# A change to a kernel

A Trainium2 kernel in raw Bass for eight cores. Each change is traced through the code before it is run; then its result is given, and at the end why.

## The inputs

The reference program's inputs, by name, type and shape, before any split over the cores:

~~~text
L0_attn_x: float32 [8, 4096, 1024]
L0_attn_bv_q: float32 [16, 64]
L0_attn_bv_k: float32 [16, 64]
L0_attn_bv_v: float32 [16, 64]
L0_ffn_w_gate: int32 [3072, 1024]
L0_ffn_w_up: int32 [3072, 1024]
L0_ffn_w_down: int32 [1024, 3072]
L1_attn_W_qkv: float32 [1024, 3072]
L1_attn_b_qkv: float32 [3072]
L1_attn_ln_w: float32 [1024]
L1_attn_ln_b: float32 [1024]
L1_ffn_packed_weight: int32 [262144]
L1_ffn_weight_scale: float32 [1]
L1_ffn_bias: float32 [1024]
~~~

## The kernel

This version passes the check below. Parts that the changes do not touch are left out, as marked.

~~~python
import numpy as np
import concourse.bass as bass
import concourse.mybir as mybir
import concourse.bass_utils as bass_utils
from contextlib import ExitStack
F32 = mybir.dt.float32
BF16 = mybir.dt.bfloat16
I32 = mybir.dt.int32
AF = mybir.ActivationFunctionType
ALU = mybir.AluOpType
AX = mybir.AxisListType
T = 4096
D = 1024
NB = 8
NH = 24
EPS = 1e-5
NF = 3
BANKS = 7
LOADS = 60
L_WD, L_QK, L_V, L_WT = 24, 48, 52, 56
TILES = 44
LAST = NB - 1
LEAD = 0.06
AHEAD = (0.06,)*8
CHUNKS = 8
ATS = 6
GROUP = 1
WRING = 5
JOBS = 8
SW = (128, 256, 384, 384, 256, 128)
SO = (0, 128, 384, 768, 1152, 1408)
BANDS = [(j, 128 * max(j - 2, 0), SW[j]) for j in range(6)]
HALVES = [(0, 0, 128), (1, 0, 256), (2, 0, 256), (3, 128, 128), (2, 256, 128), (3, 256, 256),
          (4, 256, 256), (5, 384, 128)]
def attention_visits(b):
# ... lines 36 to 44 left out
    def sums(group):
        items = [("av", b, first + 4 * j + k) for j in group for k in range(4)]
        if (group[-1] + 1) % (b + 1) == 0:
            items.append(("oe", b, group[-1] // (b + 1)))
        return items, 0.2 + 0.9 * len(group)
    for r in range(4 * n):
        c, p = divmod(2 * r, n)
        items, time = [], 0.0
        if r in due:
            items, time = sums(due[r])
        behind = 6 if b else 4
        if 2 * r > behind and (2 * r - behind) % n == 0:
            items.append(("ot", b, (2 * r - behind) // n - 1))
            time += 0.5
        if r == 0 and b < 2:
            items.append(("qs", b, 0))
        if p == n - 2 and (c < 7 or 0 < b < LAST):
            items.append(("qs", b, c + 1) if c < 7 else ("qs", b + 1, 0))
        g = first + 2 * r
        both = width(p) + width(p + 1)
        items += [("qk", b, g), ("qk", b, g + 1)]
        if r == 0 and b > 1:
            items.append(("ot", b - 1, 7))
        out.append((time + 0.1 + 0.23 * both, 0.4 + 0.8 * both, items))
    last = sums(due[4 * n + 1])[0] + ([("ot", b, 7)] if b in (0, LAST) else [])
    return out + [(0.0, 0.0, [("ot", b, 6)] + last if n == 4 else last)]
def attention_items(b):
    return [(scored / 2, item) if item[0] == "qk" else (0.0, item)
            for _, scored, items in attention_visits(b) for item in items]
def norm_items(stage, b):
    a, f, t = "a" + stage, "b" + stage, "t" + stage
    order = [(a, 0), (a, 1), (f, 0), (a, 2), (f, 1), (t, 0), (a, 3), (f, 2), (t, 1), (f, 3), (t, 2),
             (t, 3)]
    return [(1.2, (kind, b, i)) for kind, i in order]
def dense_items(b):
    out = []
    for h in range(NH):
        out += [(1.8, ("g", b, h)), (1.8, ("u", b, h))]
    if b == LAST:
        return out
    beside = dict(enumerate((("a2", 0), ("a2", 1), ("b2", 0), ("b2", 1), ("t2", 0), ("t2", 1)), 14))
    for n in range(24):
        out.append((1.8, ("y", b, n)))
        if n in beside:
            kind, i = beside[n]
            out.append((0.2, (kind, b, i)))
    for kind, i in (("a2", 2), ("a2", 3), ("b2", 2), ("b2", 3), ("t2", 2), ("t2", 3)):
        out.append((1.4, (kind, b, i)))
    out += [(1.8, ("q", b, o)) for o in range(8)]
    out.append((1.8, ("r", b, 0)))
    out += [(1.8, ("v", b, i)) for i in range(8)]
    js = range(6) if b else range(2, 6)
    out += [(0.9, ("s", b, j)) for j in js]
    return out
def last_items():
    b = LAST
    half = lambda g: ([("q", b, 8 * g + o) for o in range(8)] + [("r", b, g)])
    v = lambda i: [("v", b, i), ("v", b, 4 + i)]
    values = lambda g: [("v", b, 4 * h + 2 * g + k) for h in (0, 1) for k in (0, 1)]
    sums = lambda i: [("o", b, 2 * i), ("o", b, 2 * i + 1), ("ap", b, i)]
    chain = lambda i: [("bp", b, i), ("a3", b, i), ("b3", b, i), ("c3", b, i)]
    turn = lambda i: [("t3", b, i)]
    rows = lambda i: [("z", b, i), ("z", b, 4 + i), ("st", b, i)]
    y = lambda lo, hi: [("y", b, n) for n in range(lo, hi)]
    norm = lambda i: [("a2", b, i), ("a2", b, i + 1), ("b2", b, i), ("b2", b, i + 1)]
    t2 = lambda i: [("t2", b, i), ("t2", b, i + 1)]
    s = lambda *js: [("s", b, j) for j in js]
    return (y(0, 13) + norm(0) + y(13, 16) + t2(0) + half(0) + s(0, 1, 2) + v(0) + sums(0)
            + y(16, 20) + chain(0) + y(20, 24) + norm(2) + v(1) + s(3) + sums(1) + turn(0) + rows(0) + t2(2) + half(1) + chain(1)
            + s(4, 5, 6) + v(2) + sums(2) + turn(1) + s(7) + v(3) + sums(3) + [("bp", b, 2)] + rows(1) + [("a3", b, 2), ("bp", b, 3), ("b3", b, 2), ("c3", b, 2), ("a3", b, 3)]
            + turn(2) + [("b3", b, 3), ("c3", b, 3)] + rows(2) + turn(3) + rows(3))
def late_items(b):
    out = []
    for s in range(8):
        if s < 4:
            out += [(1.0, ("o", b, 2 * s)), (1.0, ("o", b, 2 * s + 1))]
        if 2 <= s < 6:
            out.append((1.5, ("b3", b, s - 2)))
        if 3 <= s < 7:
            out.append((1.0, ("t3", b, s - 3)))
        if 1 <= s < 5:
            out.append((1.5, ("bp", b, s - 1)))
        if 2 <= s < 6:
            out.append((1.0, ("c3", b, s - 2)))
        if 1 <= s < 5:
            out.append((1.5, ("a3", b, s - 1)))
        if s < 4:
            out.append((1.0, ("ap", b, s)))
        if 3 <= s < 7:
            out.append((1.0, ("z", b, s - 3)))
    for i in range(4):
        out += [(1.0, ("z", b, 4 + i)), (0.0, ("st", b, i))]
    return out
def prep_items(b):
    out = [("xl", b, i) for i in range(4)] if b != 1 else []
    for kind, i in (("pa", 0), ("pa", 1), ("pb", 0), ("pa", 2), ("pb", 1), ("pt", 0), ("pa", 3),
                    ("pb", 2), ("pt", 1), ("pb", 3), ("pt", 2), ("pt", 3)):
        out.append((kind, b, i))
    return out + [("ks", b, 0)]
def merged(*streams):
    return [item for _, item in merged_at(*streams)]
def merged_at(*streams):
    out = []
    for s, (lo, hi, items) in enumerate(streams):
        total, done = sum(cost for cost, _ in items) or 1.0, 0.0
        for n, (cost, item) in enumerate(items):
            out.append((lo + (hi - lo) * done / total, s, n, item))
            done += cost
    return [(at, item) for at, *_, item in sorted(out)]
def tensor_time(kind, b, i):
    if kind in ("a1", "b1", "t1") or kind in ("a2", "b2", "t2") and i > 1:
        return 1.0
    if kind == "s":
        return 9 * (BANDS if b < LAST else HALVES)[i][2] / 2300
    if kind in ("q", "r") and b == LAST:
        return 0.9
    if kind == "ot":
        return 0.5
    return {"pt": 0.5, "t1": 0.5, "t2": 0.5, "t3": 0.5, "pr": 1.8, "pc": 4.0, "g": 1.8, "u": 1.8,
            "y": 1.8, "q": 1.8, "r": 1.8, "v": 1.8, "o": 0.65, "z": 1.8}.get(kind, 0.0)
def placed(rest, visits):
    total = sum(tensor_time(*item) for item in rest)
    after = list(zip(visits, visits[1:]))
    gaps = lambda pace: [max(0.0, pace * one[1] - two[0]) for one, two in after]
    low, high = 0.0, 1000.0
    for _ in range(60):
        pace = (low + high) / 2
        low, high = (pace, high) if sum(gaps(pace)) < total else (low, pace)
    out, due, time = [], 0.0, 0.0
    rest = [(item, tensor_time(*item)) for item in rest]
    for (_, _, items), gap in zip(visits, gaps(pace) + [0.0]):
        while rest:
            item, cost = rest[0]
            whole = item[0] not in SPLIT or cost < tensor_time(*item)
            if time + cost * (0.5 if whole else 0.75) < due:
                time += cost
                out.append(rest.pop(0)[0])
            elif not whole and time + cost / 4 < due:
                time += cost / 2
                out.append(("h" + item[0], *item[1:]))
                rest[0] = (item, cost / 2)
            else:
                break
        out += items
        due += gap
    return out + [item for item, _ in rest]
def order():
    spread = lambda items: [(1.0, i) for i in items]
    product = [(1.8, ("pr", 0, n)) for n in range(16)] + [(4.0, ("pc", 0, 0))]
    seq = prep_items(0)[:4] + [("fa", 0, 0)] + prep_items(0)[4:]
    seq += [("w0", 0, 0), ("rc", 0, 0)] + [("wx", 0, n) for n in range(6)]
    seq += merged((0.0, 1.0, attention_items(0)), (0.9, 1.7, product), (1.001, 1.5, norm_items("1", 0)),
                  (1.3, 1.75, spread(prep_items(1))))
    streams = [(1.03, 1.35, spread([("wx", 0, n) for n in range(6, 12)])),
               (1.12, 1.28, spread([("tu", 0, i) for i in range(2)])),
               (1.46, 1.54, spread([("tu", 0, i) for i in range(2, 4)]))]
    for b in range(NB):
        if b > 1:
            start = b - AHEAD[b - 1]
            streams.append((start - 0.45, start - 0.12, spread(prep_items(b))))
        if b:
            streams.append((b + 1 - LEAD + 0.002, b + 1.002, norm_items("1", b)))
        streams.append((b + 1, b + 2 if b < LAST else b + 1.57, dense_items(b)))
        streams.append((b + 2, b + (2.36 if b < LAST - 1 else 2.5), late_items(b) if b < LAST else spread(last_items())))
    rest = merged_at(*streams)
    for b in range(1, NB):
        lo, hi = 1.12 if b == 1 else b - AHEAD[b - 1], b + 1 - AHEAD[b]
        part = [item for at, item in rest if lo <= at < hi]
        seq += [item for at, item in rest if at < lo] if b == 1 else []
        seq += placed(part, attention_visits(b))
    return seq + [item for at, item in rest if at >= hi]
USES_BANK = ("pt", "ot", "pr", "pc", "t1", "g", "u", "t2", "q", "r", "v", "s", "o", "t3", "z")
SPLIT = ("g", "u", "y", "q", "v", "z")
HALF = tuple("h" + kind for kind in SPLIT)
NORMS = ("pa", "a1", "a2", "ap", "a3")
def loads_of(kind, b, i):
    if kind in ("g", "u"):
        return [LOADS * b + i]
    if b == LAST and kind == "q" and i > 7:
        return [LOADS * NB + (i - 8) // 2]
    if b == LAST and kind in ("v", "z") and i % 4:
        first = LOADS * NB + (4 if i % 4 == 1 else 8) + 8 * (kind == "z") + 2 * (i // 4)
        return [first, first + 1]
    if kind == "q":
        return [LOADS * b + L_QK + i // 2]
    if kind == "y":
        return [LOADS * b + L_WD + i]
    if kind in ("v", "z"):
        first = {"v": L_V + 2 * (i // 4), "z": L_WT + 2 * (i // 4)}[kind]
        return [LOADS * b + first, LOADS * b + first + 1]
    return []
class Use:
    def __init__(self, bank, turn):
        self.bank, self.turn, self.number = bank, turn, None
class Load:
    def __init__(self, which):
        self.which, self.slot, self.before, self.turn, self.last = which, None, None, 0, None
        self.stored = 0
        n = which % LOADS
        if which >= LOADS * NB:
            n = n % 4 + (L_QK if n < 4 else L_V if n < 12 else L_WT)
        self.n = n
        self.tile = (n if n < L_WD else L_WD + (n - L_WD) % 12 if n < L_QK else
                     None if n < L_V else n - 16)
        b = which // LOADS
        last = 1 + n % 2 if n < L_WD else 0
        again = n >= L_WT or L_WD <= n < L_V
        self.converts = b <= last and not again
        self.stores = b == last and not again
class Plan:
    def __init__(self):
        base = order()
        self.step, self.unit_end = [], []
        for b in range(NB):
            for c in range(8):
                for p in range(4 * b + 4):
                    self.step.append((b, c, p))
                self.unit_end.append(len(self.step) - 1)
        nchunks = len(self.step) // 4
        self.use, self.job, self.load = {}, {}, {}
        place = {item: n for n, item in enumerate(base)}
        left, turns, held, n = [-1] * BANKS, [0] * BANKS, [], 0
        scored = max(place[item] for item in base if item[0] == "qk")
        self.slice = {}
        def take(item):
            banks = BANKS if item[1] == LAST and place[item[0:3]] > scored + 8 else NF
            bank = min((k for k in range(banks) if k not in held), key=lambda k: left[k])
            self.use[item] = Use(bank, turns[bank])
            left[bank], turns[bank] = place[item[0:3]], turns[bank] + 1
            return bank
        for item in base:
            kind, b, i = item
            if kind in HALF and kind != "hy":
                assert not held
                take((kind[1:], b, i))
            if kind in USES_BANK:
                if item not in self.use:
                    take(item)
                self.use[item].number = n
                n += 1
            if kind in ("y", "hy") and i % 6 == 0 and not held:
                held = [take(("y", b, i, 0))]
                held.append(take(("y", b, i, 1)))
            if kind == "hy" and i % 6 == 5:
                self.use["y", b, i - 5, 0].number, n = n, n + 1
            if kind == "y":
                if i % 6 == 5:
                    first, second = (self.use["y", b, i - 5, k] for k in (0, 1))
                    if first.number is None:
                        first.number, n = n, n + 1
                    second.number = n
                    for k in (0, 1):
                        left[held[k]] = place[item]
                    held = []
                self.slice[item] = n
                n += 1
            if item[0] in NORMS:
                self.job[item] = len(self.job)
            for one in loads_of(*item):
                self.load.setdefault(one, Load(one)).last = item
        free = [None] * WRING
        turns = {}
        for one in self.load.values():
            one.slot = min(range(WRING), key=lambda s: -1 if free[s] is None else place[free[s].last])
            one.before, free[one.slot] = free[one.slot], one
            turns[one.slot, one.converts] = one.turn = turns.get((one.slot, one.converts), 0) + 1
            if one.stores:
                turns[one.slot] = one.stored = turns.get(one.slot, 0) + 1
        for b in range(NB - 1):
            assert all(place["c3", b, k] < place["u", b + 1, 4 * u] for k, u in enumerate((2, 4, 5)))
            assert b > NB - 4 or place["ks", b + 2, 0] < place["o", b, 6] < place["c3", b, 3] < place["pt", b + 3, 0]
            assert place["o", b, 7] < place["u", b + 1, 13]
            assert place["v", b, 7] < place["t3", b, 0] < place["z", b, 7] < place["t2", b + 1, 0]
            assert place["u", b, NH - 1] < place["t1", b + 1, 0]
        jobs = list(self.job)
        for n in range(JOBS, len(jobs)):
            kind, b, i = jobs[n - JOBS]
            kind = {"pa": "pb", "ap": "bp"}.get(kind, "b" + kind[1])
            assert place[kind, b, i] < place[jobs[n]]
        self.converted = {one.tile: one for one in self.load.values() if one.stores}
        todo = list(self.load.values())
        self.seq = []
        chunk, summed, stored, at = CHUNKS, -1, -1, -1
        for item in base:
            if item[0] == "w0":
                while todo[0].before is None:
                    self.seq.append(("wl", 0, todo.pop(0).which))
# ... lines 332 to 340 left out
            while (chunk < nchunks and self.step[4 * chunk][0] <= stored
                   and (chunk < 2 * CHUNKS or summed >= 4 * (chunk - CHUNKS) + 3)):
                self.seq.append(("cl", 0, chunk))
                chunk += 1
            while todo and todo[0].before and at >= place[todo[0].before.last]:
                self.seq.append(("wl", 0, todo.pop(0).which))
    def t_use(self, k):
        return self.use["t" + "12"[k // 4 % 2], k // 8, k % 4].number
class Prog:
    def __init__(self, nc, es):
        self.nc, self.es, self.plan = nc, es, Plan()
        ein = lambda name, shape, dt: nc.dram_tensor(name, shape, dt, kind="ExternalInput").ap()
        mid = lambda name, shape, dt: nc.dram_tensor(name, shape, dt, kind="Internal").ap()
        self.XIN = ein("XIN", [T, D], F32)
        self.XOUT = nc.dram_tensor("XOUT", [T, D], F32, kind="ExternalOutput").ap()
# ... lines 356 to 360 left out
        self.pk = ein("pk", [128, 2048], I32)
        cols = dict(bvq=8, bvk=8, bvv=8, bq=8, bk=8, wsc=1, bv=D, lnw=D, lnb=D, bias=D)
        self.ncols = 6
        self.cin = {n: ein(n, [128, w], F32) for n, w in cols.items()}
# ... lines 365 to 367 left out
        sb = lambda name, shape, dt: es.enter_context(nc.sbuf_tensor(name, shape, dt))
# ... lines 369 to 373 left out
        self.half = sb("half", [128, 1], F32)
        self.b2 = [sb(f"b2{n}", [128, 8, 2], BF16) for n in "qk"]
        self.cq = sb("cq", [128, 8], F32)
        self.wtk = sb("wtk", [128, 8], BF16)
# ... lines 378 to 399 left out
        self.kl = sb("kl", [128, 8, 6 * 128], BF16)
# ... lines 401 to 405 left out
        kl = self.kl.ap().rearrange("p c k -> p (c k)")
# ... lines 407 to 410 left out
        klf = self.kl.ap().rearrange("p c k -> p (c k)")
        self.wk_at = [self.h[:, n * 2048:(n + 1) * 2048] for n in range(4)]
        self.wq_at = [vl[:, n * 2048:(n + 1) * 2048] for n in range(3)] + [klf[:, 4096:6144]]
        self.st6 = [sb(f"st6{i}", [128, 12], F32) for i in range(JOBS)]
        self.mv = [sb(f"mv{i}", [128, 2], F32) for i in range(JOBS)]
# ... lines 416 to 422 left out
        ps = lambda name, shape, dt: es.enter_context(nc.psum_tensor(name, shape, dt))
        self.S = [ps(f"S{i}", [128, 2, 512], F32) for i in range(2)]
        self.O = ps("O", [128, 512], F32)
        self.F = [ps(f"F{i}", [128, 512], F32) for i in range(NF)]
        self.Fb = [f.bitcast(BF16)[:] for f in self.F]
        for S in self.S:
# ... lines 429 to 431 left out
        sem = lambda n: es.enter_context(nc.semaphore(n))
        self.ld, self.io, self.msk, self.sgn, self.scl = map(sem, "ld io msk sgn scl".split())
        self.ldr = sem("ldr")
        self.al, self.b2d, self.pcd, self.pce = map(sem, "al b2d pcd pce".split())
        self.ast = sem("ast")
        self.tun, self.tst = sem("tun"), [sem(f"tst{i}") for i in range(2)]
# ... lines 438 to 445 left out
        self.kvs, self.ost = sem("kvs"), sem("ost")
        self.pf = sem("pf")
        self.fr = [sem(f"fr{i}") for i in range(BANKS)]
        self.qs, self.qk, self.sa, self.mk, self.av, self.oe = map(sem, "qs qk sa mk av oe".split())
# ... lines 450 to 453 left out
    def values(self, b):
        return self.vkl if b == 1 else self.vst[:]
    def keys_stored(self, e, b):
        e.wait_ge(*((self.kss, 16 * (b + 1)) if b < 2 else (self.kvs, 16 * (b - 1))))
    def values_stored(self, e, b):
        e.wait_ge(*((self.vst0, 16 * (b + 1)) if b < 2 else (self.kvt, 16 * (b - 1))))
    def keys(self, b):
        return self.hk if b == 1 else self.kst[:] if b else self.fq[:]
    def banded(self, b, i):
        return [(j, SO[j] + 128 * (i - max(j - 2, 0))) for j in (i, i + 1, i + 2) if b or j > 1]
    def masked(self, b, s0, n):
        if b == LAST:
            return self.fq[:].rearrange("p c k -> p (c k)")[:, s0:s0 + n]
        return self.h[:, 6656 + s0:6656 + s0 + n]
    def centred(self, n):
        if n // 4 == LAST:
            row = self.x[(LAST + 1) % 3]
            return row[:, n % 4, :], row.bitcast(I32)[:, n % 4, :]
        if n % 4 == 3:
            kst = self.kst[:].rearrange("p c k -> p (c k)")
            return kst.bitcast(F32)[:, 0:1024], kst.bitcast(I32)[:, 0:1024]
        z0 = (2048, 4096, 5120)[n % 4]
        return self.hf[:, z0:z0 + 1024], self.hi[:, z0:z0 + 1024]
def wait(e, sem, value):
    if value > 0:
        e.wait_ge(sem, value)
def wait_free(e, G, u):
    wait(e, G.fr[u.bank], u.turn)
def wait_freed(e, G, item):
    u = G.plan.use[item]
    e.wait_ge(G.fr[u.bank], u.turn + 1)
def wait_filled(e, G, item):
    number = G.plan.slice[item] if item[0] == "y" else G.plan.use[item].number
    e.wait_ge(G.pf, number + 1)
def wait_weights(e, G, load):
    one = G.plan.load[load]
    e.wait_ge((G.wc if one.converts else G.wl)[one.slot], 16 * one.turn)
def wait_slot(e, G, one):
    if one.before is not None:
        wait_filled(e, G, one.before.last)
        if one.before.stores:
            e.wait_ge(G.wst[one.slot], 16 * one.before.stored)
def sync_program(G, e):
    P = G.plan
    back, names = set(), list(G.cin)
    for kind, b, i in P.seq:
# ... lines 500 to 513 left out
        elif kind == "ks" and b > 1:
            for n in range(4):
                wait_freed(e, G, ("pt", b, n))
            e.dma_start(out=G.kvd[:, b, :, 0:512].rearrange("c p k -> p c k"),
                        in_=G.keys(b)).then_inc(G.kvs, 16)
# ... lines 519 to 526 left out
        elif kind == "tu":
            e.wait_ge(G.tun, 8 * (i + 1))
            e.dma_start(out=G.wb[TILES - 4 + i], in_=G.unpacked[i % 2]).then_inc(G.tst[i % 2], 16)
        elif kind == "pr" and i == 15:
            for n in range(16):
                wait_freed(e, G, ("pr", 0, n))
            for m in range(4):
                e.dma_start(out=G.ad[m], in_=G.aout[:, 2 * m:2 * m + 2].rearrange("p t n j -> p (t n j)")
# ... lines 535 to 565 left out
def gpsimd_program(G, e):
    P = G.plan
    def rstd(item):
        J = P.job[item]
        e.wait_ge(G.la, J + 1)
        e.tensor_tensor(out=G.rs[J % JOBS][:], in0=G.ve[J % JOBS][:], in1=G.half[:],
                        op=ALU.pow).then_inc(G.lp, 1)
    def convert(one):
        wait_slot(e, G, one)
        n = one.tile
        src = G.wgu[n] if n < 24 else G.wv[n - 36]
        e.dma_start(out=G.w[one.slot][:], in_=src).then_inc(G.wc[one.slot], 16)
# ... lines 578 to 581 left out
    for item in P.seq:
        kind, b, i = item
        if kind in NORMS:
            rstd(item)
        elif kind == "b2":
            if b == 0 and i == 0:
                e.wait_ge(G.ldr, 80)
# ... lines 589 to 597 left out
        elif kind == "fa":
            for n in range(4):
                e.wait_ge(G.xl[n], 16)
            for n in range(4):
                e.dma_start(out=G.wk_at[n], in_=G.wkt[n]).then_inc(G.al, 16)
                e.dma_start(out=G.wq_at[n], in_=G.wqt[n]).then_inc(G.al, 16)
            for n in range(4):
                e.dma_start(out=G.x[1][:, n, :], in_=G.XIN[(4 + n) * 128:(5 + n) * 128, :]
                            ).then_inc(G.x1l[n], 16)
        elif kind == "ks" and b < 2:
# ... lines 608 to 610 left out
            for n in range(4):
                wait_freed(e, G, ("pt", b, n))
            e.dma_start(out=G.kvd[:, b, :, 0:512].rearrange("c p k -> p c k"),
                        in_=G.keys(b)).then_inc(G.kss, 16)
# ... lines 615 to 620 left out
def scalar_program(G, a):
    P = G.plan
    def attend(b, g):
        _, c, p = P.step[g]
        n = 512 - 128 * p if p < 4 else 512
        a.wait_ge(G.qk, g + 1)
        wait(a, G.av, g - ATS + 1)
        a.activation(out=G.at[g % ATS][:, :, 0:n], in_=G.S[g % 2][:, :, 0:n], func=AF.Sigmoid,
                     scale=0.5).then_inc(G.sa, 1)
# ... lines 630 to 633 left out
    for item in P.seq:
        kind, b, i = item
# ... lines 636 to 638 left out
        if kind == "b3" and b == LAST:
            J = P.job["a3", b, i]
# ... lines 641 to 643 left out
            continue
        if kind not in ("pr", "g", "q", "r", "o") and (kind != "t3" or b < LAST):
            continue
        u = P.use[item]
        F, freed = G.F[u.bank], G.fr[u.bank]
        a.wait_ge(G.pf, u.number + 1)
        if kind == "pr":
            n, t0 = i // 2, i % 2 * 4
            a.activation(out=G.aout[:, t0:t0 + 4, n, :], in_=F[:].rearrange("p (t j) -> p t j", t=4),
                         func=AF.Copy).then_inc(freed, 1)
        elif kind == "g":
            if i > 1 or b:
                wait_freed(a, G, ("u", b if i > 1 else b - 1, (i - 2) % NH))
            a.activation(out=G.sg[i % 2][:], in_=F[:], func=AF.Sigmoid,
                         scale=1.0 / 127.0).then_inc(G.sd, 1)
        elif kind == "q":
# ... lines 660 to 666 left out
            a.activation(out=G.h[:, o * 512 + lo:o * 512 + lo + n], in_=F[:, 0:n], func=AF.Identity,
                         bias=G.cq[:, o:o + 1], scale=1.0 / 512.0).then_inc(freed, 1)
        elif kind == "t3":
            a.activation(out=G.fm[:, :, i * 128:(i + 1) * 128],
                         in_=G.Fb[u.bank][:, 0:1024].rearrange("p (c k) -> p c k", c=8), func=AF.Copy
# ... lines 672 to 686 left out
def tensor_program(G, t):
    P = G.plan
    def scores(b, g):
# ... lines 690 to 697 left out
        for h in (0, 1):
            r = slice(64 * h, 64 * h + 64)
            mm = t.matmul(G.S[g % 2][:, h, 0:512 - q0], keys[r, p % 4 * 128:p % 4 * 128 + 128],
                          Q[r, q0:512], start=True, stop=True)
        mm.then_inc(G.qk, 1)
    def sums(b, g):
        _, c, p = P.step[g]
# ... lines 705 to 713 left out
        for h in (0, 1):
            mm = t.matmul(G.O[64 * h:64 * h + 64, q0:512], values[:, 64 * h:64 * h + 64],
                          G.at[g % ATS][:, h, 0:512 - q0], start=p == 0, stop=p == 4 * b + 3,
                          tile_position=(0, 64 * h))
        mm.then_inc(G.av, 1)
    def turn_bf16(part, u):
        for c in range(8):
            mm = t.transpose(G.Fb[u.bank][:, c * 128:(c + 1) * 128], part(c), G.idb[:])
        mm.then_inc(G.pf, 1)
    def turn_f32(src, u):
        for i in range(4):
            mm = t.transpose(G.F[u.bank][:, i * 128:(i + 1) * 128], src[:, i * 128:(i + 1) * 128],
                             G.idf[:])
        mm.then_inc(G.pf, 1)
    def weights(load):
        return G.w[P.load[load].slot]
    def features(load, w0, u, part):
        for dc in part:
            mm = t.matmul(G.F[u.bank][:], weights(load)[:, w0 + dc * 128:w0 + dc * 128 + 128],
                          G.fq[:, dc, :], start=dc == 0, stop=dc == 7)
        if dc == 7:
            mm.then_inc(G.pf, 1)
    def token_rows(tile, loads, u, part):
        for dc in part:
            if dc % 4 == 0:
                wait_weights(t, G, loads[dc // 4])
            mm = t.matmul(G.F[u.bank][:], tile(dc),
                          weights(loads[dc // 4])[:, dc % 4 * 512:dc % 4 * 512 + 512],
                          start=dc == 0, stop=dc == 7)
        if dc == 7:
            mm.then_inc(G.pf, 1)
    def down(b, n, part):
        load = LOADS * b + L_WD + n
        wait_weights(t, G, load)
        for k in [p // 4 for p in part[::4]]:
            u, i = P.use["y", b, n - n % 6, k], 2 * (n // 12) + k
            if n % 6 == 0:
                wait_free(t, G, u)
            for j in range(4):
                h0 = (n % 6 * 4 + j) * 512 + i * 128
                mm = t.matmul(G.F[u.bank][:], G.h[:, h0:h0 + 128],
                              weights(load)[:, j * 512:j * 512 + 512],
                              start=n % 6 == 0 and j == 0, stop=n % 6 == 5 and j == 3)
            if k or n % 6 == 5:
                mm.then_inc(G.pf, 1)
    def turned(b, dc):
        k0 = 4 * b % 6 * 128
        if k0 <= 256:
            return ((G.kl[:, dc, k0:k0 + 512], 0, 512),)
        return ((G.kl[:, dc, 512:768], 0, 256), (G.kl[:, dc, 0:256], 256, 512))
    def product(n, u):
        it, jh = divmod(n, 2)
        for oc in range(8):
            wq, wk = G.wq_at[it // 2], G.wk_at[oc // 2]
            w0, k0 = (it % 2 * 8 + oc) * 128, oc % 2 * 1024 + jh * 512
            mm = t.matmul(G.F[u.bank][:], wq[:, w0:w0 + 128], wk[:, k0:k0 + 512], start=oc == 0,
                          stop=oc == 7)
        mm.then_inc(G.pf, 1)
    def bias_products(u):
        bq, bk = G.b2
        F = G.F[u.bank]
        for n in range(8):
            for oc in range(8):
                k0 = oc % 2 * 1024 + n * 128
                t.matmul(F[:, 2 * n:2 * n + 2], G.wk_at[oc // 2][:, k0:k0 + 128], bq[:, oc, :],
                         start=oc == 0, stop=oc == 7)
            for oc in range(8):
                w0 = (n % 2 * 8 + oc) * 128
                t.matmul(F[:, 16 + 2 * n:18 + 2 * n], G.wq_at[n // 2][:, w0:w0 + 128], bk[:, oc, :],
                         start=oc == 0, stop=oc == 7)
        for n in range(16):
            mm = t.matmul(F[0:1, 32:34], bq[:, n // 2, n % 2:n % 2 + 1], bk[:, n // 2, :],
                          start=n == 0, stop=n == 15)
        mm.then_inc(G.pf, 1)
    def scored(b, load, half, w0, u, part):
        for dc in part:
            for keys, lo, hi in turned(b, dc) if half is None else ((turned(b, dc)[half][0], 0, 256),):
                mm = t.matmul(G.F[u.bank][:, lo:hi], weights(load)[:, w0 + dc * 128:w0 + dc * 128 + 128],
                              keys, start=dc == 0 and lo == 0, stop=dc == 7 and hi == (512 if half is None
                                                                                       else 256))
        if dc == 7:
            mm.then_inc(G.pf, 1)
    def row(b, half, u):
        for dc in range(8):
            for keys, lo, hi in turned(b, dc) if half is None else ((turned(b, dc)[half][0], 0, 256),):
                mm = t.matmul(G.F[u.bank][0:1, lo:hi], G.wtk[:, dc:dc + 1], keys, start=dc == 0 and lo == 0,
                              stop=dc == 7 and hi == (512 if half is None else 256))
        mm.then_inc(G.pf, 1)
    def band_scores(b, i, u):
        j, q0, width = (BANDS if b < LAST else HALVES)[i]
        k0 = (4 * b - 2 + j) % 6 * 128
        for dc in range(8):
            mm = t.matmul(G.F[u.bank][:, 0:width], G.kl[:, dc, k0:k0 + 128],
                          G.h[:, dc * 512 + q0:dc * 512 + q0 + width], start=dc == 0, stop=False)
        mm = t.matmul(G.F[u.bank][:, 0:width], G.ones[:], G.srow[:, q0:q0 + width], start=False,
                      stop=True)
        mm.then_inc(G.pf, 1)
    def band_sums(b, i, half, u):
        tiles = G.banded(b, i)
        for n, (j, s0) in enumerate(tiles):
            mm = t.matmul(G.F[u.bank][:], G.masked(b, s0, 128),
                          G.vl[:, (4 * b - 2 + j) % 6, half * 512:half * 512 + 512], start=n == 0,
                          stop=n == len(tiles) - 1)
        mm.then_inc(G.pf, 1)
    t.wait_ge(G.msk, 9)
    begun = None
    for item in P.seq:
        kind, b, i = item
        part = range(8)
        if kind in HALF:
            kind, part, begun = kind[1:], range(4), (kind[1:], b, i)
        elif item == begun:
            part, begun = range(4, 8), None
        if kind == "qk":
            scores(b, i)
        elif kind == "av":
            sums(b, i)
        elif kind == "y":
            if i < 6 and part[0] == 0:
                wait_freed(t, G, ("u", b, 4 * i + 3))
            down(b, i, part)
        if kind not in USES_BANK:
            continue
        u, loads = P.use[kind, b, i], loads_of(kind, b, i)
        if kind == "pt":
            t.wait_ge(G.vb, 4 * b + i + 1)
            wait_free(t, G, u)
            turn_bf16(lambda c: G.values(b)[:, c, i, :], u)
        elif kind in ("t1", "t2"):
            k = 8 * b + 4 * (kind == "t2") + i
            t.wait_ge(G.xb, k + 1)
            wait_free(t, G, u)
            turn_bf16(lambda c: G.xnt[k % 2][:, c * 128:(c + 1) * 128], u)
        elif kind == "t3":
            t.wait_ge(G.qb, 4 * b + i + 1)
            wait_free(t, G, u)
            turn_bf16(lambda c: G.xq[i % 2][:, c * 128:(c + 1) * 128], u)
        elif kind == "ot":
            t.wait_ge(G.oe, 8 * b + i + 1)
            wait_free(t, G, u)
            turn_f32(G.of[i % 2], u)
        elif kind in ("g", "u"):
            if part[0] == 0:
                if kind == "g" and i == 0:
                    for n in range(4):
                        wait_freed(t, G, ("t1", b, n))
                wait_weights(t, G, loads[0])
                wait_free(t, G, u)
            features(loads[0], 1024 * (kind == "u"), u, part)
        elif kind == "pr":
            if i == 0:
                t.wait_ge(G.al, 128)
            wait_free(t, G, u)
            product(i, u)
        elif kind == "pc":
            t.wait_ge(G.b2d, 4)
            wait_free(t, G, u)
            bias_products(u)
        elif kind == "r":
            wait_free(t, G, u)
            row(b, i if b == LAST else None, u)
        elif kind == "q":
            if part[0] == 0:
                if i % 8 == 0:
                    for n in range(4) if b < LAST else (i // 4, i // 4 + 1):
                        wait_freed(t, G, ("t2", b, n))
                wait_weights(t, G, loads[0])
                wait_free(t, G, u)
            scored(b, loads[0], i // 8 if b == LAST else None, 1024 * (i % 2), u, part)
        elif kind == "v":
            if part[0] == 0:
                wait_free(t, G, u)
            k0 = (4 * b + i % 4) % 6 * 128
            token_rows(lambda dc: G.kl[:, dc, k0:k0 + 128], loads, u, part)
        elif kind == "s":
            half = i // 4 if b == LAST else 0
            wait_freed(t, G, ("q", b, 8 * half + 7))
            wait_freed(t, G, ("r", b, half))
            wait_free(t, G, u)
            band_scores(b, i, u)
        elif kind == "o":
            if b < LAST:
                wait_freed(t, G, ("v", b, 7))
                wait_freed(t, G, ("s", b, i // 2 + 2))
            else:
                wait_freed(t, G, ("v", b, 4 + i // 2))
                wait_freed(t, G, ("s", b, (2, 3, 6, 7)[i // 2]))
            wait_free(t, G, u)
            band_sums(b, i // 2, i % 2, u)
        elif kind == "z":
            if part[0] == 0:
                wait_freed(t, G, ("t3", b, i % 4))
                wait_free(t, G, u)
            k0 = i % 4 * 128
            token_rows(lambda dc: G.fm[:, dc, k0:k0 + 128], loads, u, part)
def vector_program(G, v):
    P = G.plan
    con = G.con
    def statistics(item, row):
        J = P.job[item]
        st, mv = G.st6[J % JOBS], G.mv[J % JOBS]
        v.bn_stats(out=st[:, 0:6], in_=row[:, 0:512])
        v.bn_stats(out=st[:, 6:12], in_=row[:, 512:1024]).then_inc(G.ls, 1)
        v.wait_ge(G.ls, J + 1)
        v.bn_aggr(out=mv[:], in_=st[:]).then_inc(G.lv, 1)
        v.wait_ge(G.lv, J + 1)
        v.tensor_scalar(out=G.ve[J % JOBS][:], in0=mv[:, 1:2], scalar1=EPS, scalar2=None,
                        op0=ALU.add).then_inc(G.la, 1)
    def normalise(item, out, row, done):
        J = P.job[item]
        v.wait_ge(G.lp, J + 1)
        v.tensor_scalar(out=out, in0=row, scalar1=G.mv[J % JOBS][:, 0:1], scalar2=G.rs[J % JOBS][:],
                        op0=ALU.subtract, op1=ALU.mult).then_inc(done, 1)
    def scale(b, i):
        n, J = 4 * b + i, P.job["a3", b, i]
        mean, rs = G.mv[J % JOBS][:, 0:1], G.rs[J % JOBS][:]
# ... lines 930 to 950 left out
    def clip(b, i):
# ... lines 952 to 959 left out
        if n > 1:
            wait_filled(v, G, ("t3", (n - 2) // 4, (n - 2) % 4))
        v.tensor_scalar(out=G.xq[n % 2][:], in0=zi, scalar1=127.0, scalar2=None,
                        op0=ALU.min).then_inc(G.qb, 1)
    def wait_filled_tile(k):
        if k > 1:
            v.wait_ge(G.pf, P.t_use(k - 2) + 1)
    def unpack(n):
        half, g = divmod(n, 2)
# ... lines 969 to 996 left out
    for item in P.seq:
        kind, b, i = item
# ... lines 999 to 1011 left out
        elif kind == "qs":
            if b == 0 and i == 0:
# ... lines 1014 to 1016 left out
                for n in (0, 1):
                    two, one = G.b2[n], con["b" + "qk"[n]]
                    v.tensor_copy(out=two[:, :, 0], in_=one[:]).then_inc(G.b2d, 1)
                    v.wait_ge(G.b2d, 2 * n + 1)
                    v.tensor_tensor(out=two[:, :, 1], in0=one[:], in1=two[:, :, 0],
                                    op=ALU.subtract).then_inc(G.b2d, 1)
                v.wait_ge(G.scl, 1)
            g = 4 * (8 * sum(range(1, b + 1)) + i * (b + 1))
            if b:
                v.wait_ge(G.cl[g // 4 % CHUNKS], 16 * (g // 4 // CHUNKS))
            elif i == 0:
                for n in range(4):
                    wait_freed(v, G, ("pt", 0, n))
            if 8 * b + i > 1:
                v.wait_ge(G.qk, P.unit_end[8 * b + i - 2] + 1)
# ... lines 1032 to 1039 left out
        elif kind == "oe":
# ... lines 1041 to 1044 left out
            v.tensor_scalar(out=G.of[i % 2][:], in0=G.O[:], scalar1=con["bvv"][:, i:i + 1],
                            scalar2=None, op0=ALU.mult).then_inc(G.oe, 1)
        elif kind == "a1":
            wait_freed(v, G, ("ot", b, 7))
            statistics(item, x[:, i, :])
        elif kind == "a2":
            wait_freed(v, G, ("y", b, 12 * (i // 2) + 6, i % 2))
            statistics(item, x[:, i, :])
        elif kind in ("b1", "b2"):
            k = 8 * b + 4 * (kind == "b2") + i
            wait_filled_tile(k)
            normalise(("a" + kind[1], b, i), G.xnt[k % 2][:], x[:, i, :], G.xb)
# ... lines 1057 to 1077 left out
        elif kind == "y" and i % 6 == 5:
            for k in (0, 1):
                u = P.use["y", b, i - 5, k]
                part = x[:, 2 * (i // 12) + k, i // 6 % 2 * 512:i // 6 % 2 * 512 + 512]
                v.wait_ge(G.pf, u.number + 1)
                v.scalar_tensor_tensor(out=part, in0=G.F[u.bank][:], scalar=1.0 / 127.0, in1=part,
                                       op0=ALU.mult, op1=ALU.add).then_inc(G.fr[u.bank], 1)
        if kind not in USES_BANK or kind in ("pr", "q", "r", "o") or kind == "t3" and b == LAST:
            continue
        u = P.use[item]
        F, Fb, freed = G.F[u.bank], G.Fb[u.bank], G.fr[u.bank]
        v.wait_ge(G.pf, u.number + 1)
        if kind == "pt":
            if b > 2:
                G.keys_stored(v, b - 1)
            v.tensor_copy(out=G.keys(b)[:, :, i * 128:(i + 1) * 128],
                          in_=Fb[:, 0:1024].rearrange("p (c k) -> p c k", c=8)).then_inc(freed, 1)
        elif kind in ("t1", "t2", "t3"):
            fm, k0 = G.fq if kind == "t1" else G.fm, i * 128
            if kind == "t2":
                fm, k0 = G.kl, (4 * b + i) % 6 * 128
                if b == 0 and i == 0:
                    v.wait_ge(G.tst[0], 32)
                    v.wait_ge(G.tst[1], 32)
            if kind == "t1" and b == i == 0:
                G.keys_stored(v, 0)
            v.tensor_copy(out=fm[:, :, k0:k0 + 128],
                          in_=Fb[:, 0:1024].rearrange("p (c k) -> p c k", c=8)).then_inc(freed, 1)
        elif kind == "pc":
            one = lambda n: F[:, n:n + 16].rearrange("p (c k) -> p c k", k=2)
            v.tensor_copy(out=G.cq[:], in_=one(0)[:, :, 0]).then_inc(G.pcd, 1)
# ... lines 1109 to 1153 left out
_NC = []
def _get_nc():
    if not _NC:
        nc = bass.Bass("TRN2", target_bir_lowering=False, dynamic_dma_scratch_size=8192)
        with ExitStack() as es:
            G = Prog(nc, es)
# ... lines 1160 to 1167 left out
def _stage_consts(inputs):
# ... lines 1169 to 1190 left out
    b = g("L1_attn_b_qkv")
    c["bq"], c["bk"], c["bv"] = cols(b[:1024]), cols(b[1024:2048]), rows(b[2048:])
    c["lnw"], c["lnb"] = rows(g("L1_attn_ln_w")), rows(g("L1_attn_ln_b"))
    c["bias"] = rows(g("L1_ffn_bias"))
# ... lines 1195 to 1197 left out
def kernel(**inputs):
    x = np.asarray(inputs["L0_attn_x"]).astype(np.float32)
    consts = _stage_consts(inputs)
    nc = _get_nc()
    in_maps = [dict(consts, XIN=np.ascontiguousarray(x[b])) for b in range(8)]
    res = bass_utils.run_bass_kernel_spmd(nc, in_maps, core_ids=list(range(8)))
    return np.stack([np.asarray(res.results[b]["XOUT"]) for b in range(8)], axis=0).astype(np.float32)
~~~

## The check

Each version is built for the chip and then run in the instruction-level simulator with its race detector on. The run must end, and the outputs must be finite and agree with the reference within bounds. A version can fail by a data race, a semaphore race, a deadlock, NaN or inf, wrong values, a read of memory that it has not written, or a refusal by the build. The simulator fills memory that was never written with NaN and refuses most reads of bytes that still belong to an earlier tile. The race detector takes semaphore waits and drains, with what follows from them, as order. Queue order serves between TensorE's matmuls and transposes, except in the row-tile case below; on another engine it does not order a compute instruction's write after an earlier compute instruction's read, whatever the distance. It also counts as data races, when nothing orders them, two engines on one PSUM bank and 32-partition quadrant, reads included; two matmuls from different row tiles of one tiling mode into one bank and quadrant; and two Pool instructions in which different Q7 cores both read or both write the same 16 partitions, the cores being counted from each operand's start partition. A wait on an engine's compute instruction covers its earlier compute instructions. Most reads of SBUF or PSUM bytes last written under another tensor's name are refused, padding included.

## Change 1, to the kernel above

~~~diff
--- before.py
+++ after.py
@@ -88,11 +88,12 @@
         if n in beside:
             kind, i = beside[n]
             out.append((0.2, (kind, b, i)))
-    for kind, i in (("a2", 2), ("a2", 3), ("b2", 2), ("b2", 3), ("t2", 2), ("t2", 3)):
-        out.append((1.4, (kind, b, i)))
+    out += [(0.7, (kind, b, i)) for kind, i in (("a2", 2), ("a2", 3), ("b2", 2), ("b2", 3))]
+    out += [(1.8, ("v", b, i)) for i in range(2)]
+    out += [(0.7, ("t2", b, i)) for i in (2, 3)]
+    out += [(1.8, ("v", b, i)) for i in range(2, 7)]
     out += [(1.8, ("q", b, o)) for o in range(8)]
-    out.append((1.8, ("r", b, 0)))
-    out += [(1.8, ("v", b, i)) for i in range(8)]
+    out += [(1.8, ("r", b, 0)), (1.8, ("v", b, 7))]
     js = range(6) if b else range(2, 6)
     out += [(0.9, ("s", b, j)) for j in js]
     return out
@@ -152,8 +153,10 @@
             done += cost
     return [(at, item) for at, *_, item in sorted(out)]
 def tensor_time(kind, b, i):
-    if kind in ("a1", "b1", "t1") or kind in ("a2", "b2", "t2") and i > 1:
+    if kind in ("a1", "b1", "t1"):
         return 1.0
+    if kind in ("a2", "b2", "t2") and i > 1:
+        return 0.2
     if kind == "s":
         return 9 * (BANDS if b < LAST else HALVES)[i][2] / 2300
     if kind in ("q", "r") and b == LAST:
~~~

### Trace

1. The hunks, in order.
   - `dense_items`, blocks 0 to 6. The norm tail was a2(2,3), b2(2,3), t2(2,3), then q0-7, r, v0-7. It becomes a2(2,3), b2(2,3), v0, v1, t2(2), t2(3), v2-v6, q0-7, r, v7. This touches `G.kl` reads by `v`, `G.kl` writes by the `t2` copies, the rotation of the three F banks with `fr`, and the order of the weight loads.
   - `tensor_time`. a2/b2/t2 with i > 1 drop from 1.0 to 0.2. This moves attention visits relative to dense items and touches no buffer directly.

2. What `v` reads. The tensor branch computes `k0 = (4 * b + i % 4) % 6 * 128` and passes `G.kl[:, dc, k0:k0 + 128]` to `token_rows`. So v0 and v4 read token tile 0, v1 and v5 tile 1, v2 and v6 tile 2, v3 and v7 tile 3. The writer is VectorE, in the `t2` branch: `fm, k0 = G.kl, (4 * b + i) % 6 * 128`, then a `tensor_copy` with `.then_inc(freed, 1)`. For b = 6, tiles 0 to 3 lie in slots 0, 1, 2, 3.

3. What `v` waits for. The printed branch holds only `wait_free(t, G, u)`, and `token_rows` adds `wait_weights(t, G, loads[dc // 4])`. Neither names `t2`. The wait that names it is in `q`: `for n in range(4) ...: wait_freed(t, G, ("t2", b, n))`. Before the change q0 stood ahead of every `v` on the TensorE queue, so that wait covered them. Now v0 to v6 stand ahead of q0.

4. Question: are v0 and v1 covered by the bank rotation? At y18 two banks are held, so `take` has only the third, called A. The `beside` list puts t2(0) after y18 and t2(1) after y19, both inside that hold, so both use A. At y23 the held banks get `left = place[y23]`, later than A's last use. The next bank user is v0 (or an inserted item), and it takes A. Its `wait_free` asks for `fr[A] >= turn`, a count that includes both `t2` copies. v0 and v1 therefore read tiles already written. This part closes on `min(..., key=lambda k: left[k])` with `wait_free`.

5. The next uses, with no outside item between, with held banks B and C:
   - v0 takes A, v1 takes B, t2(2) takes C, t2(3) takes A, v2 takes B, v3 takes C, v4 takes A.
   - v2's `wait_free` on B counts v1's release. VectorE releases v1 before it reaches the t2(2) item in `P.seq`, so that count says nothing about the t2(2) copy.
   - v2 then reads tile 2 of `kl`, which that copy writes.
   - v3's `wait_free` on C counts t2(2)'s release, which precedes the t2(3) copy on VectorE. v3 reads tile 3, written by t2(3).
   - v4 waits on A and so learns of t2(3), too late for v3.

6. Question: does another wait order them? t2(2) and t2(3) on TensorE wait for `G.xb`, raised by b2(2) and b2(3), which precede the copies on VectorE. The weights for v0 to v3 are one pair of loads, `L_V + 2 * (i // 4)`, already awaited at v0. Those waits point to DMAs gated by `wait_filled`, a TensorE count, and not by `fr`. TensorE queue order places v2 after the transpose t2(2) into PSUM, but the copy from PSUM to `kl` is on another engine. The Trainium skill's architecture overview says engines run in parallel and synchronize only through semaphores.

7. Question: do interleaved items always shift the rotation? One extra bank user between t2(2) and v2 would put v2 on C and v3 on A, covering both. For b = 6 the dense work falls in the visits of block 7. There is no `prep_items(8)`, and late items of block 5 end at 7.36, far before v2 near 7.8. `norm_items("1", 7)` begins at 7.942. The remaining source of bank users is `ot`, about one per chunk of 16 visits. Each visit gap carries one or two dense items, so an `ot` would have to land in one narrow place, and in each of seven blocks.

8. Attention waits inside `scores` and `sums` are partly left out. They may wait on VectorE work such as `qs`, `oe` or masking. A `qs` or `oe` item comes once a chunk, and would need to sit after t2(2) or t2(3) in the order and before v2 or v3, in every block. The printed schedule gives no such regularity. The hidden lines cannot be read further.

9. Other places.
   - `place["v", b, 7] < place["t3", b, 0]` still holds, since v7 ends before the s items.
   - `o` still waits for v7's release.
   - Loads: the two second V loads stay occupied until v7, leaving three slots of `WRING = 5` for the four q loads, each freed after two q items. No cycle shows.
   - Block 0: `wq_at` lies partly in `vl`, read by `pr` and `pc`. Those stand in the first `merged` call, which is appended whole ahead of `rest`, and v0 stands in `rest`.
   - The `tensor_time` change alters only placement, and the plan's asserts rest on relations within streams or widely spaced.

10. Weighing. v2 against the t2(2) copy and v3 against the t2(3) copy are a TensorE read and a VectorE write of the same `kl` bytes with no semaphore between them in at least one block. If the read ran first it could also take older bytes, so wrong values are possible too. The unordered access is what a race detector should report first. Forecast: a data race on `kl`. The remaining doubt is whether hidden attention waits or an `ot` cover every block.

Verdict before the run: it fails with a data race (chance of passing: 6 in 100).

### Result

The version failed with a data race.

~~~text
RaceCondition: Single-core race (core 0)
READ(kl) without proper synchronization with prior op WRITE(kl) which is DVE instruction #335, but this READ is only synchronized with DVE instructions through #334.
Prior Instruction I-27183 : DVE TensorCopy out=[dt.bfloat16@kl_set+256:[[6144, 128], [768, 8], [1, 128]]] in=[dt.bfloat16@F0_set:[[1024, 128], [1, 1024]]]  update:S[fr0]++1
Current Instruction I-9698 :  PE Matmult out=[dt.float32@F2_set:[[512, 128], [1, 512]]] in=[dt.bfloat16@w3_set:[[2048, 128], [1, 512]], dt.bfloat16@kl_set+256:[[6144, 128], [1, 128]]] start_tensor_calc=True stop_tensor_calc=False tile_size=(128, 128) tile_position=(0, 0) 
~~~

## Trying a fix

Step 5 found this. The copy into `kl` from element 256, `(4 * b + i) % 6 == 2`, is t2(2) of likely block 0, read from `F0`; v2's first matmul, into `F2`, knows VectorE only through #334, not #335. `v` must wait for its own tile's copy.

~~~diff
--- before.py
+++ after.py
@@ -886,4 +886,5 @@
         elif kind == "v":
             if part[0] == 0:
+                wait_freed(t, G, ("t2", b, i % 4))
                 wait_free(t, G, u)
             k0 = (4 * b + i % 4) % 6 * 128
~~~

Every `v`, halved or whole, now waits for the release carried by the copy it reads, whatever the bank rotation. All four t2 items precede their readers on both queues, so no cycle appears, and later releases of that bank follow the counted one. PSUM order still covers the writes into `vl`. What remains is a second fault from moving `v` ahead of `q`, in left-out lines or in the ring of weight slots; the printed waits show none. Chance of passing: 88 in 100.

The patched version passed the check.

The run confirms the forecast: with the added wait the check passes, and no second fault shows in it; nothing was run on a chip. The patch cures the fault. For v2 and v3 it supplies the missing order, while v0, v1 and block 7, whose `q` items already wait, gain only a redundant wait. No part of the change is taken back. The block number in the cause stays a likely reading.

## Why change 1 failed

The deciding rule is the one that step 6 takes from the Trainium skill's architecture overview: engines run in parallel and are ordered only through semaphores. In blocks 0 to 6 of the passing kernel the loop of `wait_freed(t, G, ("t2", b, n))` under `q` protected every `v`, because q0 stood ahead of them all on the TensorE queue. A chip could be harmed as well, since the matmul could take old `kl` bytes (not run).

The trace in hindsight. The forecast was right, by the real cause. Step 5 decided it, and the message fits it. Step 7 is false in part: "One extra bank user between t2(2) and v2 would put v2 on C and v3 on A, covering both". If that user precedes t2(3), it takes A and t2(3) takes B, so v3 on A learns only of the extra user's release, not of t2(3). Step 7's "one or two dense items" per gap does not hold in every block: the 33 visits of block 1 share more than 80 dense items of block 0, over two a visit on average. Step 8 rested on left-out attention lines. The result settles that these did not cover the reported read, likely v2; v3 against t2(3) is not named. The patched version closes both pairs by the added wait.

To carry over. When items on one engine's queue are reordered, list the waits that a moved reader got only from an item that used to precede it, and check that its own waits cover the other engine's copy into the bytes it reads. A wait on a rotating bank covers only the work up to that bank's last release.
